# A change to a kernel

A Trainium2 kernel in raw Bass. Each change is traced through the code before it is run; then its result is given, and at the end why.

## The kernel

This version passes the check below. Parts that the changes do not touch are left out, as marked.

~~~python
from contextlib import ExitStack
import concourse.bass as bass
from concourse import mybir
P = 128
G = 5
# ... lines 6 to 19 stand in the diff
JG = 4
EPS = 1e-5
F32 = mybir.dt.float32
BF16 = mybir.dt.bfloat16
I32 = mybir.dt.int32
ALU = mybir.AluOpType
ACT = mybir.ActivationFunctionType
AX = mybir.AxisListType.X
# ... lines 28 to 34 stand in the diff
    NP = largest_divisor(N, 125)
    J = N // NP
    GR = J // JG
    GU = largest_divisor(GR, 5)
    CH = GR // GU
    SPP = largest_divisor(S, 125)
    SK = S // SPP
    NWIN = -(-N // WIN)
    AW = NWIN * WIN + WIN
    NC = -(-N // (GB * P))
# ... lines 45 to 49 left out
    def before(b, r, k):
        return b + (r - k) // R0, (r - k) % R0
    with ExitStack() as ctx:
        def sb(name, shape, dt=F32):
            return ctx.enter_context(nc.sbuf_tensor(name, shape, dt))
        def psum(name, shape):
            return ctx.enter_context(nc.psum_tensor(name, shape, F32))
        def sem(name):
            return ctx.enter_context(nc.semaphore(name))
        def sems(name, ring):
            return [sem(f"{name}{r}") for r in range(ring)]
        h0_dram = nc.dram_tensor("h0_table", [N, D], F32).ap()
        h1_dram = nc.dram_tensor("h1_table", [N, D], F32).ap()
        base_dram = nc.dram_tensor("base_table", [S], I32).ap()
        key_dram = nc.dram_tensor("key_table", [S, 1, P], F32).ap()
        span_dram = nc.dram_tensor("span_table", [S], I32).ap()
        w_ps = psum("w_ps", [P, 2, 3, 512])
        hp_ps = psum("hp_ps", [P, 512])
# ... lines 68 to 74 stand in the diff
        iota_ps, rows_ps = hp_ps[:, 0:WIN], hp_ps[:, WIN:WIN + GB]
        acc = sb("acc", [D, AW])
        x_sb = sb("x_sb", [NP, J * D])
# ... lines 78 to 85 left out
        rel_sb = sb("rel_sb", [P, T])
        base_row, span_row = sb("base_row", [1, S], I32), sb("span_row", [1, S], I32)
        span_max = sb("span_max", [1, 1], I32)
        base_bc = sb("base_bc", [P, S], I32)
        least, most = sb("least", [SPP, SK]), sb("most", [SPP, SK])
        least_i, span_i = sb("least_i", [SPP, SK], I32), sb("span_i", [SPP, SK], I32)
        iota_sb = sb("iota_sb", [P, WIN])
# ... lines 93 to 100 stand in the diff
        si_raw, si_sb = sb("si_raw", [JG * D, JG * D]), sb("si_sb", [JG * D, JG * D])
        idx = sb("idx", [P, R0, G], I32)
# ... lines 103 to 126 stand in the diff
        x_in, dst_in, dstt_in, const_in, part_in = (
            sem(n) for n in ("x_in", "dst_in", "dstt_in", "const_in", "part_in"))
# ... lines 129 to 135 stand in the diff
            "act_staged", "pool_staged", "folded", "added"))
        res_out = sem("res_out")
        si_scaled, feat_staged, turned, turned_copied, si_done, si_added = (
            sem(n) for n in ("si_scaled", "feat_staged", "turned", "turned_copied", "si_done", "si_added"))
        idx0_in, z0_in, ew_in = (sems(n, R0) for n in ("idx0_in", "z0_in", "ew_in"))
        msg0_ready, sum0_ready, acc0_done = sem("msg0_ready"), sem("sum0_ready"), sem("acc0_done")
        keys_in = [sem(f"keys_in{r}") for r in range(PEG)]
        table_padded, table_in, split_act, split_dve = (
# ... lines 144 to 154 stand in the diff
                body(0, s, s)
            with eng.Fori(1, full) as b:
                for r in range(ring):
                    body(b, r, None)
            for s in range(full * ring, S + lag):
                body(s // ring, s % ring, s)
# ... lines 161 to 168 left out
        def stage_columns(op, n, k, js, staged):
            for j in js:
                col = acc[:, 0:N].rearrange("r (p j) -> r j p", p=NP)[:, bass.ds(n * JG + j, 1), :]
                last = op(stage[j * D:(j + 1) * D, k:k + 1], col)
            last.then_inc(staged, 1)
        span_ready = sem("span_ready")
# ... lines 175 to 181 stand in the diff
        block = ctx.enter_context(nc.Block())
        @block.sync
        def _(sp):
            sp.dma_start(x_sb[:], x.rearrange("(p j) d -> p (j d)", p=NP)).then_inc(x_in, 16)
            sp.dma_start(key_part[:], src_pe.rearrange("(p k) e -> p (k e)", p=SPP)).then_inc(part_in, 16)
# ... lines 187 to 193 stand in the diff
                for c in range(CH):
                    sp.wait_ge(h_ready, turn * CH + c + 1)
                    cols = slice(c * J // CH * D, (c + 1) * J // CH * D)
                    sp.dma_start(dram.rearrange("(p j) d -> p (j d)", p=NP)[:, cols], big[0:NP, cols]).then_inc(h_out, 16)
# ... lines 198 to 247 left out
            def wide_loads(layer, loads):
                with if_wide(sp):
                    with sp.Fori(0, S) as n:
                        sp.wait_ge(wide_free[layer], n + 1)
                        for to, of in loads:
                            sp.dma_start(to, of[n]).then_inc(wide_in[layer], 16)
                    sp.wait_ge(wide_free[layer], S + 1)
# ... lines 255 to 273 stand in the diff
            sp.wait_ge(res_out, 16)
        @block.gpsimd
        def _(pool):
            pool.memset(acc[:], 0.0).then_inc(cleared, 1)
            pool.wait_ge(cleared, 1)
            pool.memset(ft_sb[2 * D:], 0.0).then_inc(cleared, 1)
            pool.wait_ge(cleared, 2)
# ... lines 281 to 286 stand in the diff
                    pool.wait_ge(idx_in[r], (b + 1) * 16)
                    if s is None or s >= ring:
                        pool.nop(nofuse=True)
                        pool.wait_ge(used, n - ring + 1)
                    pool.nop(nofuse=True)
                    for u in range(tiles):
                        pool.indirect_dma_start(
# ... lines 294 to 300 stand in the diff
            supertiles(pool, R0, gathers(R0, h0_dram, idx0_in, z0_in, sum0_ready, GT))
            def wide_gathers(layer, rows, loads):
                with if_wide(pool):
                    with pool.Fori(0, S) as n:
                        pool.wait_ge(wide_in[layer], (n + 1) * 16 * loads)
                        pool.nop(nofuse=True)
                        for u in range(G):
                            pool.indirect_dma_start(
                                z[:, 0, u, :], None, rows,
                                bass.IndirectOffsetOnAxis(ap=idx[:, 0, u:u + 1], axis=0)).then_inc(wide_z[layer], 16)
            wide_gathers(0, h0_dram, 2)
            def pool_stages(layer):
                pool.wait_ge((acc0_done, acc1_done)[layer], S)
                with if_wide(pool):
                    pool.wait_ge(wide_free[layer], S + 1)
                def stage_share(n, k, first, g):
                    if not first:
                        pool.wait_ge(folded[layer], n - GU + 1)
                        pool.nop(nofuse=True)
                    stage_columns(pool.tensor_copy, n, k, (3,), pool_staged[layer])
# ... lines 321 to 332 stand in the diff
        def _(act):
            act.wait_ge(var_ready, 1)
# ... lines 335 to 340 stand in the diff
            for t in range(2):
                for h, half in enumerate(table_halves):
                    if t > 0:
                        act.wait_ge(split_dve, h + 1)
                    nc.scalar.activation(flat_parts[:, t, half], table[:, half], ACT.Copy).then_inc(split_act, 1)
            def weigh(b, r, s):
# ... lines 347 to 349 left out
                for u in range(G):
                    if u == GT:
                        act.wait_ge(selected, n + 1)
                    last = nc.scalar.activation(z[:, r, u, :], z[:, r, u, :], ACT.Copy, scale=ew_sb[:, r, u:u + 1])
                last.then_inc(msg0_ready, 1)
            supertiles(act, R0, weigh)
            act.wait_ge(acc0_done, S)
# ... lines 357 to 386 left out
            groups(act, si_copies)
            copy_turned(GR - 1, GU - 1)
            def relu_halves(q):
# ... lines 390 to 421 stand in the diff
        def _(pe):
            def sum0(b, r, s):
                n = b * R0 + r
                k = r % PEG
                if s == 0:
                    pe.wait_ge(split_dve, 4)
                if s is None or s < S:
                    pe.wait_ge(pick_ready, n + 1)
                    if s is None or s >= PEG:
                        pe.wait_ge(selected, n - PEG + 1)
                    for blk in range(GB):
                        for t in range(3):
                            mm = pe.matmul(fold_ps[:, k, 0:NC * D], pick[k][:, blk, :], parts[:, t, :, blk, :],
                                           start=(blk == 0 and t == 0), stop=(blk == GB - 1 and t == 2))
                    mm.then_inc(picked, 1)
                if s is None or s >= 4:
                    v = (r - 4) % R0
                    pe.wait_ge(msg0_ready, n - 3)
                    if s is None or s >= 6:
                        pe.wait_ge(acc0_done, n - 5)
                    for u in range(G):
                        mm = pe.matmul(total0_ps[v % 2], z[:, v, u, :], onehot[:, v, u, :],
                                       start=(u == 0), stop=(u == G - 1))
                    mm.then_inc(sum0_ready, 1)
            supertiles(pe, R0, sum0, lag=4)
            def wide_sums(layer, before, sums):
                with if_wide(pe):
                    with pe.Fori(0, S) as n:
                        before(n)
                        with pe.Fori(0, NWIN) as w:
                            pe.wait_ge(wide_hot[layer], n * NWIN + w + 1)
                            pe.nop(nofuse=True)
                            sums(n * NWIN + w).then_inc(wide_sum[layer], 1)
            def wide_sums0(turn):
                for u in range(G):
                    mm = pe.matmul(total0_ps[0], z[:, 0, u, :], onehot[:, 0, u, :],
# ... lines 458 to 461 left out
            def folds(layer):
                def fold(n, k, first, g):
                    pe.wait_ge(act_staged[layer], n + 1)
                    pe.wait_ge(pool_staged[layer], n + 1)
                    if not first:
                        pe.wait_ge(added[layer], n - GU + 1)
                    pe.matmul(fold_ps[0:NP, k, 0:P], stage[:, k], id_sb[:], start=True, stop=True
                              ).then_inc(folded[layer], 1)
# ... lines 470 to 476 stand in the diff
                          start=True, stop=True).then_inc(si_done, 1)
            def turn(n, k, first, g):
                pe.wait_ge(feat_staged, n + 1)
                if first:
                    pe.wait_ge(added[0], GR)
                else:
                    pe.wait_ge(si_added, n - GU + 1)
                pe.transpose(fold_ps[:, k, 0:NP], feat[0:NP, k], id_sb[0:NP, 0:NP]).then_inc(turned, 1)
# ... lines 485 to 488 left out
            def hidden(r):
                return pe.matmul(hp_ps[:, 0:HALF], w1_sb[:], ft_sb[:, r, :], start=True, stop=True)
            def weights(q, meanwhile=lambda: None):
                for u in (4, 0, 1, 2, 3):
                    if u == 3:
                        meanwhile()
# ... lines 495 to 540 stand in the diff
                hidden(0).then_inc(hidpre_ready, 1)
                pe.wait_ge(hid_ready, n + S + 1)
# ... lines 543 to 552 stand in the diff
        def _(dve):
            def view(t):
                return t[0:NP, 0:J * D].rearrange("p (j d) -> p j d", d=D)
            def centre(first, count, step, ready, at):
                def columns(t):
                    return view(t)[:, bass.ds(first, count), :]
                def column_stats(t):
                    return t[:, bass.ds(first, count)]
                dve.wait_ge(ready, at)
                nc.vector.tensor_reduce(column_stats(st_sum), columns(x_sb), AX, ALU.add).then_inc(norm_step, 1)
                dve.wait_ge(norm_step, step + 1)
                nc.vector.tensor_scalar(column_stats(st_neg), column_stats(st_sum), -1.0 / D, None, ALU.mult
                                        ).then_inc(norm_step, 1)
                dve.wait_ge(norm_step, step + 2)
                nc.vector.tensor_tensor(columns(big), columns(x_sb),
                                        column_stats(st_neg).unsqueeze(2).to_broadcast([NP, count, D]),
                                        ALU.add).then_inc(norm_step, 1)
                dve.wait_ge(norm_step, step + 3)
                nc.vector.tensor_tensor(columns(squares), columns(big), columns(big), ALU.mult).then_inc(norm_step, 1)
            def normalise(turn, step):
                dve.wait_ge(norm_step, step)
                nc.vector.tensor_reduce(st_var[:], view(squares), AX, ALU.add).then_inc(var_step, 1)
                dve.wait_ge(var_step, turn * 2 + 1)
                nc.vector.tensor_scalar(st_eps[:], st_var[:], 1.0 / D, EPS, ALU.mult, ALU.add).then_inc(var_ready, 1)
# ... lines 577 to 579 left out
                for c in range(CH):
                    cols = slice(c * J // CH, (c + 1) * J // CH)
# ... lines 582 to 593 left out
            nc.vector.tensor_reduce(least[:], dst_s, AX, ALU.min).then_inc(reduced, 1)
            nc.vector.tensor_reduce(most[:], dst_s, AX, ALU.max).then_inc(reduced, 1)
# ... lines 596 to 604 left out
            nc.vector.tensor_reduce(span_max[:], span_row[:], AX, ALU.max).then_inc(span_ready, 1)
# ... lines 606 to 613 left out
            def tile_columns(t, n):
                return t[:, bass.ds(n * G, G)]
            def one_hots(n, r, slots):
# ... lines 617 to 625 stand in the diff
                nc.vector.tensor_tensor(at, at, total_ps, ALU.add).then_inc(done, 1)
            def make_pick(n, b, r, s):
                k = r % PEG
                dve.wait_ge(keys_in[k], (b * (R0 // PEG) + r // PEG + 1) * 16)
                if s is None or s >= PEG:
                    dve.wait_ge(picked, n - PEG + 1)
# ... lines 632 to 634 left out
            def select_group(n, b, r):
                k = r % PEG
                done = n * 3
# ... lines 638 to 640 left out
                dve.wait_ge(group_step, done + 1)
# ... lines 642 to 644 left out
                dve.wait_ge(group_step, done + 2)
# ... lines 646 to 648 left out
                dve.wait_ge(group_step, done + 3)
                nc.vector.tensor_reduce(z[:, r, GT, :], group_prod.rearrange("p c d -> p d c"), AX, ALU.add
                                        ).then_inc(selected, 1)
            def layer0(b, r, s):
# ... lines 653 to 655 left out
                if s is None or s < S:
                    make_pick(n, b, r, s)
                if s is None or 3 <= s <= S + 2:
                    bv, v = before(b, r, 3)
                    one_hots(n - 3, v, iota_ps)
                    select_group(n - 3, bv, v)
# ... lines 662 to 670 stand in the diff
                    dve.wait_ge(last_add, S)
                    dve.nop(nofuse=True)
                    dve.engine_nop().then_inc(free, 1)
                    with dve.Fori(0, S) as n:
                        dve.wait_ge(wide_z[layer], (n + 1) * 16 * G)
                        dve.nop(nofuse=True)
                        before(n)
                        rel = tile_columns(rel_sb, n)
                        nc.vector.tensor_scalar(wide_near[:], rel, float(WIN), float(2 * AW), ALU.is_lt, ALU.mult
                                                ).then_inc(stepped, 1)
                        nc.vector.tensor_tensor(wide_dst[:], rel, base_bc[:, bass.ds(n, 1)].to_broadcast([P, G]),
                                                ALU.add).then_inc(stepped, 1)
                        dve.wait_ge(stepped, n * 3 + 2)
                        nc.vector.tensor_tensor(wide_dst[:], wide_dst[:], wide_near[:], ALU.add).then_inc(stepped, 1)
                        dve.wait_ge(stepped, n * 3 + 3)
                        dve.nop(nofuse=True)
                        with dve.Fori(0, NWIN) as w:
                            turn = n * NWIN + w
# ... lines 689 to 694 stand in the diff
                                                    ).then_inc(added, 1)
                            at = acc[:, bass.ds(w * WIN, WIN)]
                            nc.vector.tensor_tensor(at, at, total_ps, ALU.add).then_inc(added, 1)
                            dve.wait_ge(added, turn * 2 + 2)
                            dve.nop(nofuse=True)
                        dve.engine_nop().then_inc(free, 1)
            def wide_messages0(n):
                dve.wait_ge(wide_in[0], (n + 1) * 32)
# ... lines 703 to 707 left out
            def add_folded(layer, n, k):
                dve.wait_ge(folded[layer], n + 1)
                nc.vector.tensor_tensor(group_columns(n), group_columns(n), fold_ps[0:NP, k, 0:JG * D],
                                        ALU.add).then_inc(added[layer], 1)
# ... lines 712 to 717 left out
            def add_si(n, k, first, g):
                dve.wait_ge(si_done, n + 1)
# ... lines 720 to 782 stand in the diff
    import concourse.bacc as bacc
    from concourse.bass_utils import run_bass_kernel_spmd
    a = {k: np.ascontiguousarray(v) for k, v in inputs.items()}
    N, E = a["x"].shape[0], a["src"].shape[0]
    S = E // SUP
    assert S * SUP == E
    w1 = a["L1_gnn_W1"]
    w1_2 = np.zeros((P, P), w1.dtype)
    w1_2[:D, :HID], w1_2[D:2 * D, HID:] = w1, w1
# ... lines 792 to 813 stand in the diff
        "dst_t": a["dst"].reshape(S * G, P).T,
        "ew_t": a["edge_weight"].reshape(S, G, P).transpose(0, 2, 1),
        "sh_t": a["edge_attr_4"].reshape(S, G, P, 4).transpose(0, 2, 1, 3).reshape(S, P, G * 4),
        "ft": a["edge_attr_32"].reshape(S, 2, HALF, D).transpose(0, 1, 3, 2).reshape(S, 2 * D, HALF),
        "w1_2": w1_2, "b1_2": b1_2, "w2_aug": w2_aug, "si_mat": si_mat.reshape(JG * D, JG * D),
# ... lines 819 to 825 stand in the diff
    for name, v in arrays.items():
        v = np.ascontiguousarray(v)
        sent[f"in_{name}"] = v
        args.append(nc.dram_tensor(f"in_{name}", v.shape, mybir.dt.from_np(v.dtype), kind="ExternalInput").ap())
# ... lines 830 to 833 stand in the diff
~~~

## The check

Each version is built for the chip and then run in the instruction-level simulator with its race detector on. The run must end, and the outputs must be finite and agree with the reference within bounds. A version can fail by a data race, a semaphore race, a deadlock, NaN or inf, wrong values, a read of memory that it has not written, or a refusal by the build. The simulator fills memory that was never written with NaN and refuses most reads of bytes that still belong to an earlier tile. The race detector takes semaphore waits and drains, with what follows from them, as order. Queue order serves between TensorE's matmuls and transposes, except in the row-tile case below; on another engine it does not order a compute instruction's write after an earlier compute instruction's read, whatever the distance. It also counts as data races, when nothing orders them, two engines on one PSUM bank and 32-partition quadrant, reads included; two matmuls from different row tiles of one tiling mode into one bank and quadrant; and two Pool instructions in which different Q7 cores both read or both write the same 16 partitions, the cores being counted from each operand's start partition. A wait on an engine's compute instruction covers its earlier compute instructions. Most reads of SBUF or PSUM bytes last written under another tensor's name are refused, padding included.

## Change 1, to the kernel above

~~~diff
--- before.py
+++ after.py
@@ -6,14 +6,15 @@
 SUP = G * P
 HALF = SUP // 2
 WIN = 32
-RING = 4
 R0 = 6
+R1 = 6
 MUL = 8
 D = 4 * MUL
 HID = 64
 BLK = MUL * MUL
 WN = 4 * BLK
-HV = (MUL // 2) * 3 * MUL
+PC = 5 * MUL
+C110 = 3 ** -0.5
 PEG = 3
 GB = 8
 GT = G - 1
@@ -28,7 +29,7 @@
 def largest_divisor(n, most):
     return max(k for k in range(1, most + 1) if n % k == 0)
 def gnn_two_layers(nc, x, src_t, src_pe, dst_flat, dst_t, ew_t, sh_t, ft, w1_2, b1_2, w2_aug, si_mat, iota,
-                   rows, ident, sel, out):
+                   rows, ident, stacked, out):
     N = x.shape[0]
     S = src_t.shape[0]
     T = S * G
@@ -68,7 +69,8 @@
         sc_ps = psum("sc_ps", [P, 512])
         wts_ps = [w_ps[:, q].rearrange("p k n -> p (k n)")[:, 0:G * WN].rearrange("p (g n) -> p g n", g=G)
                   for q in range(2)]
-        sums_ps = sc_ps[:, 0:2 * WIN].rearrange("p (k n) -> p k n", k=2)
+        sums_ps = sc_ps[:, 0:MUL * PC]
+        sums_i = sums_ps.rearrange("p (i c) -> p i c", i=MUL)
         total1_ps = [w_ps[0:D, q, 2, 256:256 + WIN] for q in range(2)]
         fold_ps = w_ps[:].rearrange("p q k n -> p (q k) n")
         total0_ps = [fold_ps[0:D, PEG + q, 0:WIN] for q in range(2)]
@@ -93,8 +95,9 @@
         rows_sb = sb("rows_sb", [P, GB])
         wide_dst, wide_near = sb("wide_dst", [P, G]), sb("wide_near", [P, G])
         id_sb = sb("id_sb", [P, P])
-        sel_sb = sb("sel_sb", [P, 2, D])
-        sums_sb = sb("sums_sb", [P, 2, WIN])
+        stacked_sb = sb("stacked_sb", [P, WIN])
+        reduced_sb = sb("reduced_sb", [P, 2, MUL, 4])
+        one_sb = sb("one_sb", [P, 1])
         w1_sb = sb("w1_sb", [P, P])
         b1_sb = sb("b1_sb", [P, 1])
         w2_sb = sb("w2_sb", [P, WN])
@@ -103,24 +106,24 @@
         ew_sb = sb("ew_sb", [P, R0, G])
         z = sb("z", [P, R0, G, D])
         onehot = sb("onehot", [P, R0, G, WIN])
-        ft_sb = sb("ft_sb", [P, RING, HALF])
-        sh_sb = sb("sh_sb", [P, RING, G, 4])
+        ft_sb = sb("ft_sb", [P, R1, HALF])
+        sh_sb = sb("sh_sb", [P, R1, G, 4])
         hid = sb("hid", [P, 2, SUP])
-        coef = sb("coef", [P, G, MUL + D])
+        coef = sb("coef", [P, 2, G, MUL, 5])
+        near = sb("near", [P, G, WIN])
         vsh = sb("vsh", [P, G, MUL, 3])
         p011 = sb("p011", [P, G, MUL, MUL])
         t011 = sb("t011", [P, G, MUL])
-        p101 = sb("p101", [P, G, MUL, 3 * MUL])
-        prod1 = sb("prod1", [P, 2, G, 2 * MUL, MUL])
-        prod2 = sb("prod2", [P, 2, G, P])
+        prod = sb("prod", [P, 3, G, MUL, PC])
+        tail = sb("tail", [P, 3, G, 3 * MUL])
         parts = stage_flat[:, 0:3 * KD // 2].bitcast(BF16).rearrange("p (t c b d) -> p t c b d", t=3, c=NC, b=GB)
         flat_parts = parts.rearrange("p t c b d -> p t (c b d)")
         table = big[:, 0:KD]
         table_halves = [slice(0, KD // 2), slice(KD // 2, KD)]
-        pick = [t[:, 0:GB * P // 2].bitcast(BF16).rearrange("p (b e) -> p b e", b=GB) for t in (
-            prod1[:, 0].rearrange("p g i o -> p (g i o)"), prod1[:, 1].rearrange("p g i o -> p (g i o)"),
-            prod2[:, 0].rearrange("p g c -> p (g c)"))]
-        group_prod = p101[:].rearrange("p g i c -> p (g i c)")[:, 0:NC * D].rearrange("p (c d) -> p c d", d=D)
+        pick = [prod[:, t].rearrange("p g i c -> p (g i c)")[:, 0:GB * P // 2].bitcast(BF16).rearrange(
+            "p (b e) -> p b e", b=GB) for t in range(PEG)]
+        group_prod = prod[:, 0].rearrange("p g i c -> p (g i c)")[:, GB * P // 2:GB * P // 2 + NC * D].rearrange(
+            "p (c d) -> p c d", d=D)
         key = feat
         key_part, key_low = sb("key_part", [SPP, SK * P], I32), sb("key_low", [SPP, SK * P])
         group_id, group_hot = sb("group_id", [P, 1], I32), sb("group_hot", [P, NC])
@@ -129,7 +132,7 @@
         key_cut, key_out, consts_ready = sem("key_cut"), sem("key_out"), sem("consts_ready")
         reduced, table_ready, tab_out, tab_in, rel_ready = (
             sem(n) for n in ("reduced", "table_ready", "tab_out", "tab_in", "rel_ready"))
-        cleared, ones_set, pads_set = sem("cleared"), sem("ones_set"), sem("pads_set")
+        cleared, ones_set = sem("cleared"), sem("ones_set")
         norm_step, var_step, var_ready, std_ready, h_ready, h_out = (
             sem(n) for n in ("norm_step", "var_step", "var_ready", "std_ready", "h_ready", "h_out"))
         act_staged, pool_staged, folded, added = ([sem(f"{n}{layer}") for layer in (0, 1)] for n in (
@@ -144,11 +147,12 @@
             sem(n) for n in ("table_padded", "table_in", "split_act", "split_dve"))
         pick_ready, picked, group_step, selected = (
             sem(n) for n in ("pick_ready", "picked", "group_step", "selected"))
-        idx1_in, z1_in, sh_in, ft_in = (sems(n, RING) for n in ("idx1_in", "z1_in", "sh_in", "ft_in"))
+        idx1_in, z1_in, sh_in, ft_in = (sems(n, R1) for n in ("idx1_in", "z1_in", "sh_in", "ft_in"))
         hidpre_ready, hid_ready, wts_ready, wts_used = (
             sem(n) for n in ("hidpre_ready", "hid_ready", "wts_ready", "wts_used"))
-        prod_step, msg1_ready, sum1_ready, sum1_copied, total1_ready, acc1_done = (
-            sem(n) for n in ("prod_step", "msg1_ready", "sum1_ready", "sum1_copied", "total1_ready", "acc1_done"))
+        coef_ready, hot1_ready, near_ready = (sem(n) for n in ("coef_ready", "hot1_ready", "near_ready"))
+        prod_step, msg1_ready, sum1_ready, sum1_reduced, acc1_done = (
+            sem(n) for n in ("prod_step", "msg1_ready", "sum1_ready", "sum1_reduced", "acc1_done"))
         def supertiles(eng, ring, body, lag=0):
             full = S // ring
             for s in range(ring):
@@ -175,7 +179,7 @@
         wide_free, wide_in, wide_z = ([sem(f"{n}{layer}") for layer in (0, 1)] for n in ("wide_free", "wide_in", "wide_z"))
         wide_step, wide_hot, wide_sum = ([sem(f"{n}{layer}") for layer in (0, 1)] for n in ("wide_step", "wide_hot", "wide_sum"))
         wide_added = [sem("wide_added0"), sem("wide_added1")]
-        wide_partial, wide_copied = sem("wide_partial"), sem("wide_copied")
+        wide_partial, wide_reduced = sem("wide_partial"), sem("wide_reduced")
         def if_wide(eng):
             eng.wait_ge(span_ready, 1)
             return eng.If(eng.value_load(span_max[0:1, 0:1], min_val=0, max_val=N - 1) >= WIN)
@@ -187,7 +191,7 @@
             sp.dma_start(dst_sb[:],
                          dst_flat.rearrange("(p e) -> p e", p=SPP)).then_inc(dst_in, 16)
             sp.dma_start(rel_sb[:].bitcast(I32), dst_t).then_inc(dstt_in, 16)
-            for to, of in ((iota_sb, iota), (rows_sb, rows), (id_sb, ident), (sel_sb, sel), (w1_sb, w1_2), (b1_sb, b1_2),
+            for to, of in ((iota_sb, iota), (rows_sb, rows), (id_sb, ident), (stacked_sb, stacked), (w1_sb, w1_2), (b1_sb, b1_2),
                            (w2_sb, w2_aug), (si_raw, si_mat)):
                 sp.dma_start(to[:], of).then_inc(const_in, 16)
             def store_features(turn, dram):
@@ -255,19 +259,19 @@
             wide_loads(0, [(idx[:, 0, :], src_t), (ew_sb[:, 0, :], ew_t)])
             store_features(1, h1_dram)
             def load1(b, r, s):
-                n = b * RING + r
-                if s is not None and s < RING:
+                n = b * R1 + r
+                if s is not None and s < R1:
                     sp.wait_ge(z0_in[r], uses(r) * 16 * GT)
                 else:
                     sp.wait_ge(z1_in[r], b * 16 * G)
                 sp.dma_start(idx[:, r, :], src_t[n]).then_inc(idx1_in[r], 16)
-                if s is None or s >= RING:
-                    sp.wait_ge(hidpre_ready, n - RING + 1)
+                if s is None or s >= R1:
+                    sp.wait_ge(hidpre_ready, n - R1 + 1)
                 sp.dma_start(ft_sb[0:2 * D, r, :], ft[n]).then_inc(ft_in[r], 16)
-                if s is None or s >= RING:
-                    sp.wait_ge(msg1_ready, n - RING + 1)
+                if s is None or s >= R1:
+                    sp.wait_ge(msg1_ready, n - R1 + 1)
                 sp.dma_start(sh_sb[:, r].rearrange("p g c -> p (g c)"), sh_t[n]).then_inc(sh_in[r], 16)
-            supertiles(sp, RING, load1)
+            supertiles(sp, R1, load1)
             wide_loads(1, [(idx[:, 0, :], src_t), (ft_sb[0:2 * D, 0, :], ft), (sh_sb[:, 0].rearrange("p g c -> p (g c)"), sh_t)])
             sp.wait_ge(added[1], GR)
             sp.dma_start(out.rearrange("(p j) d -> p (j d)", p=NP), x_sb[:]).then_inc(res_out, 16)
@@ -281,6 +285,8 @@
             pool.memset(hid[HID:], 0.0).then_inc(cleared, 1)
             pool.wait_ge(cleared, 3)
             pool.memset(hid[HID:HID + 1], 1.0).then_inc(ones_set, 1)
+            pool.wait_ge(ones_set, 1)
+            pool.memset(one_sb[:], 1.0).then_inc(ones_set, 1)
             def gathers(ring, rows, idx_in, z_in, used, tiles):
                 def gather(b, r, s):
                     n = b * ring + r
@@ -294,7 +300,7 @@
                             z[:, r, u, :], None, rows,
                             bass.IndirectOffsetOnAxis(ap=idx[:, r, u:u + 1], axis=0)).then_inc(z_in[r], 16)
                 return gather
-            pool.wait_ge(ones_set, 1)
+            pool.wait_ge(ones_set, 2)
             pool.nop(nofuse=True)
             pool.wait_ge(h_out, 16 * CH)
             pool.memset(table[:, N // P * D:KD], 0.0).then_inc(table_padded, 1)
@@ -321,12 +327,10 @@
                 groups(pool, stage_share)
             pool_stages(0)
             pool.wait_ge(folded[0], GR)
-            pool.memset(prod2[:, :, :, HV + 3 * MUL:P], 0.0).then_inc(pads_set, 1)
-            pool.wait_ge(pads_set, 1)
             pool.memset(acc[:], 0.0).then_inc(cleared, 1)
             pool.wait_ge(h_out, 32 * CH)
             pool.nop(nofuse=True)
-            supertiles(pool, RING, gathers(RING, h1_dram, idx1_in, z1_in, msg1_ready, G))
+            supertiles(pool, R1, gathers(R1, h1_dram, idx1_in, z1_in, msg1_ready, G))
             wide_gathers(1, h1_dram, 3)
             pool_stages(1)
         @block.scalar
@@ -335,6 +339,8 @@
             nc.scalar.activation(st_std[:], st_eps[:], ACT.Sqrt).then_inc(std_ready, 1)
             act.wait_ge(const_in, 16 * 8)
             nc.scalar.activation(si_sb[:], si_raw[:], ACT.Copy, scale=MUL ** -0.5).then_inc(si_scaled, 1)
+            w2_110 = w2_sb[:].rearrange("p (i c) -> p i c", i=MUL)[:, :, 0:MUL]
+            nc.scalar.activation(w2_110, w2_110, ACT.Copy, scale=C110)
             nc.scalar.activation(iota_ps, iota_sb[:], ACT.Copy).then_inc(consts_ready, 1)
             nc.scalar.activation(rows_ps, rows_sb[:], ACT.Copy).then_inc(consts_ready, 1)
             act.wait_ge(table_in, 16 * (4 + (N % P > 0)))
@@ -390,32 +396,45 @@
                 nc.scalar.activation(hid[0:HID, q, 0:HALF], hp_ps[0:HID, 0:HALF], ACT.Relu, bias=b1_sb[0:HID])
                 nc.scalar.activation(hid[0:HID, q, HALF:SUP], hp_ps[HID:P, 0:HALF], ACT.Relu,
                                      bias=b1_sb[HID:P]).then_inc(hid_ready, 1)
-            def copy_sums():
-                return nc.scalar.activation(sums_sb[:], sums_ps, ACT.Copy)
+            def scale_rows(n, r, q):
+                for u in range(G):
+                    last = nc.scalar.activation(coef[:, q, u, :, 1:5], z[:, r, u, :].rearrange("p (i c) -> p i c", c=4),
+                                                ACT.Copy, scale=sh_sb[:, r, u, 0:1])
+                last.then_inc(coef_ready, 1)
             def relu(b, r, s):
-                n = b * RING + r
-                if s is None or s >= 3:
-                    act.wait_ge(sum1_ready, n - 2)
-                    copy_sums().then_inc(sum1_copied, 1)
-                if s is not None and s >= S:
-                    return
+                n = b * R1 + r
+                q = r % 2
                 if s == 0:
-                    act.wait_ge(ones_set, 1)
+                    act.wait_ge(ones_set, 2)
                 act.wait_ge(hidpre_ready, n + 1)
                 if s is None or s >= 2:
                     act.wait_ge(wts_ready, n - 1)
-                relu_halves(r % 2)
-            supertiles(act, RING, relu, lag=3)
+                relu_halves(q)
+                if s is None or s >= 1:
+                    act.wait_ge(hot1_ready, n)
+                for u in range(G):
+                    last = nc.scalar.activation(near[:, u, :], iota_sb[:], ACT.Abs, scale=-1.0,
+                                                bias=rel_sb[:, bass.ds(n * G + u, 1)])
+                last.then_inc(near_ready, 1)
+                act.wait_ge(z1_in[r], (b + 1) * 16 * G)
+                act.wait_ge(sh_in[r], (b + 1) * 16)
+                if s is None or s >= 2:
+                    act.wait_ge(wts_used, n - 1)
+                scale_rows(n, r, q)
+                act.wait_ge(near_ready, n + 1)
+                nc.scalar.activation(onehot[:, r], near[:], ACT.Relu, scale=-1.0, bias=one_sb[:]).then_inc(hot1_ready, 1)
+            supertiles(act, R1, relu)
             act.wait_ge(acc1_done, S)
             with if_wide(act):
                 with act.Fori(0, S) as n:
                     act.wait_ge(hidpre_ready, n + S + 1)
                     act.nop(nofuse=True)
                     relu_halves(0)
-                    with act.Fori(0, NWIN) as w:
-                        act.wait_ge(wide_partial, n * NWIN + w + 1)
-                        act.nop(nofuse=True)
-                        copy_sums().then_inc(wide_copied, 1)
+                    act.wait_ge(wide_z[1], (n + 1) * 16 * G)
+                    act.nop(nofuse=True)
+                    act.wait_ge(wide_in[1], (n + 1) * 48)
+                    act.nop(nofuse=True)
+                    scale_rows(n + S, 0, 0)
                 act.wait_ge(wide_free[1], S + 1)
             act_stages(act_staged[1], folded[1])
         @block.tensor
@@ -470,7 +489,7 @@
                 groups(pe, fold)
             folds(0)
             pe.wait_ge(si_scaled, 1)
-            pe.wait_ge(ones_set, 1)
+            pe.wait_ge(ones_set, 2)
             def self_interaction(n, k):
                 pe.wait_ge(turned_copied, n + 1)
                 pe.matmul(fold_ps[0:NP, k, P:2 * P], stage[:, k], si_sb[:],
@@ -495,46 +514,57 @@
                     mm = pe.matmul(wts_ps[q][:, u, :], hid[:, q, u * P:(u + 1) * P], w2_sb[:],
                                    start=True, stop=True)
                 return mm
-            def window_sums(r):
+            def window_sums(r, v):
+                quarter = MUL * PC // 4
+                def columns(u):
+                    return prod[:, v, u].rearrange("p i c -> p (i c)")
+                def part(k):
+                    return slice(k * WIN, (k + 1) * WIN)
+                for u in range(G - 1):
+                    pe.matmul(sums_ps[part(u), :], onehot[:, r, u, :], columns(u), start=True, stop=False)
                 for u in range(G):
-                    pe.matmul(sums_ps[:, 0, :], prod1[:, r % 2, u].rearrange("p i o -> p (i o)"),
-                              onehot[:, r, u, :], start=(u == 0), stop=(u == G - 1))
-                for u in range(G):
-                    mm = pe.matmul(sums_ps[:, 1, :], prod2[:, r % 2, u, :], onehot[:, r, u, :],
-                                   start=(u == 0), stop=(u == G - 1))
+                    pe.matmul(sums_i[part(u % 4), 0, 2 * MUL:PC], onehot[:, r, u, :], tail[:, v, u, :],
+                              start=False, stop=False)
+                for k in range(4):
+                    cols = slice(k * quarter, (k + 1) * quarter)
+                    mm = pe.matmul(sums_ps[part(k), cols], onehot[:, r, G - 1, :], columns(G - 1)[:, cols],
+                                   start=False, stop=True)
                 return mm
-            def product_sums(q):
-                for blk in range(2):
-                    mm = pe.matmul(total1_ps[q], sel_sb[:, blk, :], sums_sb[:, blk, :], start=(blk == 0), stop=(blk == 1))
-                return mm
+            def fold_sums(k, q):
+                return pe.matmul(total1_ps[q], reduced_sb[:, k].rearrange("p o c -> p (o c)"), stacked_sb[:],
+                                 start=True, stop=True)
             def edge_layer(b, r, s):
-                n = b * RING + r
-                if s is None or s >= 3:
-                    v = (r - 3) % RING
-                    pe.wait_ge(msg1_ready, n - 2)
-                    window_sums(v).then_inc(sum1_ready, 1)
-                def totals():
-                    if s is None or s >= 3:
-                        pe.wait_ge(sum1_copied, n - 2)
-                        if s is None or s >= 4:
-                            pe.wait_ge(acc1_done, n - 3)
-                        product_sums((r - 3) % 2).then_inc(total1_ready, 1)
-                if s is None or 1 <= s <= S:
-                    q = (r - 1) % 2
-                    if s == 1:
-                        pe.wait_ge(si_added, GR)
-                    pe.wait_ge(hid_ready, n)
-                    if s is None or s >= 3:
-                        pe.wait_ge(wts_used, n - 2)
-                    weights(q, totals).then_inc(wts_ready, 1)
-                else:
-                    totals()
+                n = b * R1 + r
+                q = (r - 1) % 2
                 if s is None or s < S:
                     pe.wait_ge(ft_in[r], (b + 1) * 16)
                     if s is None or s >= 1:
                         pe.wait_ge(hid_ready, n)
                     hidden(r).then_inc(hidpre_ready, 1)
-            supertiles(pe, RING, edge_layer, lag=3)
+                if s == 1:
+                    pe.wait_ge(si_added, GR)
+                if s is None or 1 <= s <= S:
+                    pe.wait_ge(hid_ready, n)
+                if s is None or 3 <= s <= S + 2:
+                    pe.wait_ge(wts_used, n - 2)
+                if s is not None and s >= S + 3:
+                    pe.wait_ge(acc1_done, n - 7)
+                def total():
+                    if s is None or s >= 6:
+                        pe.wait_ge(sum1_reduced, n - 5)
+                        return fold_sums(r % 2, q)
+                if s is None or 1 <= s <= S:
+                    weights(q, total).then_inc(wts_ready, 1)
+                elif s > S:
+                    total().then_inc(wts_ready, 1)
+                if s is None or 3 <= s <= S + 2:
+                    v = (r - 3) % R1
+                    pe.wait_ge(msg1_ready, n - 2)
+                    pe.wait_ge(hot1_ready, n - 2)
+                    if s is None or s >= 4:
+                        pe.wait_ge(sum1_reduced, n - 3)
+                    window_sums(v, v % 3).then_inc(sum1_ready, 1)
+            supertiles(pe, R1, edge_layer, lag=6)
             def wide_weights(n):
                 pe.wait_ge(wide_in[1], (n + 1) * 48)
                 pe.nop(nofuse=True)
@@ -543,10 +573,10 @@
                 pe.nop(nofuse=True)
                 weights(0).then_inc(wts_ready, 1)
             def wide_sums1(turn):
-                window_sums(0).then_inc(wide_partial, 1)
-                pe.wait_ge(wide_copied, turn + 1)
+                window_sums(0, 0).then_inc(wide_partial, 1)
+                pe.wait_ge(wide_reduced, turn + 1)
                 pe.nop(nofuse=True)
-                return product_sums(1)
+                return fold_sums(0, 0)
             wide_sums(1, wide_weights, wide_sums1)
             folds(1)
         @block.vector
@@ -617,9 +647,9 @@
                 return nc.vector.tensor_tensor(
                     onehot[:, r], slots.unsqueeze(1).to_broadcast([P, G, WIN]),
                     tile_columns(rel_sb, n).unsqueeze(2).to_broadcast([P, G, WIN]), ALU.is_equal)
-            def take_sums(n, s, ready, done, total_ps):
-                base = dve.value_load(base_row[0:1, bass.ds(n, 1)], min_val=0, max_val=N - 1)
-                dve.wait_ge(ready, n + 1)
+            def first_column(n):
+                return dve.value_load(base_row[0:1, bass.ds(n, 1)], min_val=0, max_val=N - 1)
+            def take_sums(n, s, base, done, total_ps):
                 if s is None or s >= 1:
                     dve.wait_ge(done, n)
                 at = acc[:, bass.ds(base, WIN)]
@@ -662,9 +692,11 @@
                 if s is None or s >= 5:
                     if s == 5:
                         dve.wait_ge(cleared, 1)
-                    take_sums(n - 5, None if s is None else s - 5, sum0_ready, acc0_done, total0_ps[(r - 5) % 2])
+                    base = first_column(n - 5)
+                    dve.wait_ge(sum0_ready, n - 4)
+                    take_sums(n - 5, None if s is None else s - 5, base, acc0_done, total0_ps[(r - 5) % 2])
             supertiles(dve, R0, layer0, lag=5)
-            def wide_supertiles(layer, before, last_add, total_ps):
+            def wide_supertiles(layer, before, last_add, total_ps, between=lambda turn: None):
                 free, stepped, hot, summed = wide_free[layer], wide_step[layer], wide_hot[layer], wide_sum[layer]
                 added = wide_added[layer]
                 with if_wide(dve):
@@ -689,6 +721,7 @@
                             nc.vector.tensor_tensor(
                                 onehot[:, 0], iota_sb[:].unsqueeze(1).to_broadcast([P, G, WIN]),
                                 wide_dst[:].unsqueeze(2).to_broadcast([P, G, WIN]), ALU.is_equal).then_inc(hot, 1)
+                            between(turn)
                             dve.wait_ge(summed, turn + 1)
                             dve.nop(nofuse=True)
                             nc.vector.tensor_scalar(wide_dst[:], wide_dst[:], float(-WIN), None, ALU.add
@@ -720,63 +753,79 @@
                 nc.vector.tensor_tensor(group_columns(n), group_columns(n), fold_ps[0:NP, k, P:P + JG * D],
                                         ALU.add).then_inc(si_added, 1)
             groups(dve, add_si)
-            STEPS = 6
-            def products(n, r, q, meanwhile):
+            STEPS = 4
+            def reduce_sums(k):
+                nc.vector.tensor_reduce(reduced_sb[:, k, :, 0],
+                                        sums_i[:, :, 0:2 * MUL].rearrange("p i (b o) -> p o i b", b=2),
+                                        mybir.AxisListType.XY, ALU.add)
+                return nc.vector.tensor_reduce(reduced_sb[:, k, :, 1:4].rearrange("p o m -> p m o"),
+                                               sums_i[:, :, 2 * MUL:PC].rearrange("p i (m o) -> p m o i", m=3),
+                                               AX, ALU.add)
+            def products(n, r, q, v, ready, take, reduce):
                 def step(i):
                     dve.wait_ge(prod_step, n * STEPS + i)
-                wts = wts_ps[q]
-                s_in, v_in = z[:, r, :, 0:MUL], z[:, r, :, MUL:D]
-                sh0, sh1 = sh_sb[:, r, :, 0:1], sh_sb[:, r, :, 1:4]
-                nc.vector.tensor_tensor(vsh[:], v_in.rearrange("p g (i m) -> p g i m", m=3),
-                                        sh1.unsqueeze(2).to_broadcast([P, G, MUL, 3]), ALU.mult).then_inc(prod_step, 1)
-                nc.vector.tensor_tensor(coef[:, :, MUL:], z[:, r], sh0.to_broadcast([P, G, D]),
+                wts = w_ps[:, q].rearrange("p k n -> p (k n)")[:, 0:G * WN].rearrange("p (e c) -> p e c", c=4 * MUL)
+                cf = coef[:, q].rearrange("p g i c -> p (g i) c")
+                pr = prod[:, v].rearrange("p g i c -> p (g i) c")
+                z_g = z[:, r].rearrange("p g (i c) -> p g i c", c=4)
+                z_s = z[:, r].rearrange("p g (i c) -> p (g i) c", c=4)[:, :, 0:1]
+                sh1 = sh_sb[:, r, :, 1:4]
+                nc.vector.tensor_tensor(vsh[:], z_g[:, :, :, 1:4], sh1.unsqueeze(2).to_broadcast([P, G, MUL, 3]),
                                         ALU.mult).then_inc(prod_step, 1)
-                meanwhile()
                 step(1)
-                nc.vector.tensor_reduce(coef[:, :, 0:MUL], vsh[:], AX, ALU.add).then_inc(prod_step, 1)
-                dve.wait_ge(wts_ready, n + 1)
-                nc.vector.tensor_tensor(p011[:], wts[:, :, 2 * BLK:3 * BLK].rearrange("p g (i o) -> p g i o", i=MUL),
-                                        s_in.unsqueeze(3).to_broadcast([P, G, MUL, MUL]), ALU.mult).then_inc(prod_step, 1)
+                nc.vector.tensor_reduce(cf[:, :, 0], vsh[:].rearrange("p g i m -> p (g i) m"), AX, ALU.add
+                                        ).then_inc(prod_step, 1)
+                dve.wait_ge(wts_ready, ready)
+                nc.vector.tensor_tensor(p011[:].rearrange("p g i o -> p (g i) o"), wts[:, :, 2 * MUL:3 * MUL],
+                                        z_s.to_broadcast([P, G * MUL, MUL]), ALU.mult).then_inc(prod_step, 1)
+                take()
+                dve.wait_ge(coef_ready, n + 1)
+                nc.vector.tensor_tensor(pr[:, :, 2 * MUL:PC].rearrange("p e (m o) -> p e m o", m=3),
+                                        wts[:, :, 3 * MUL:4 * MUL].unsqueeze(2).to_broadcast([P, G * MUL, 3, MUL]),
+                                        cf[:, :, 2:5].unsqueeze(3).to_broadcast([P, G * MUL, 3, MUL]), ALU.mult)
                 step(2)
-                coef_v = coef[:, :, 2 * MUL:].rearrange("p g (i m) -> p g i m", m=3)
-                for m in range(3):
-                    last = nc.vector.tensor_tensor(
-                        p101[:, :, :, m * MUL:(m + 1) * MUL],
-                        wts[:, :, 3 * BLK:].rearrange("p g (i o) -> p g i o", i=MUL),
-                        coef_v[:, :, :, m:m + 1].to_broadcast([P, G, MUL, MUL]), ALU.mult)
-                last.then_inc(prod_step, 1)
+                nc.vector.tensor_tensor(pr[:, :, 0:2 * MUL].rearrange("p e (b o) -> p e b o", b=2),
+                                        wts[:, :, 0:2 * MUL].rearrange("p e (b o) -> p e b o", b=2),
+                                        cf[:, :, 0:2].unsqueeze(3).to_broadcast([P, G * MUL, 2, MUL]), ALU.mult
+                                        ).then_inc(wts_used, 1)
                 step(3)
-                nc.vector.tensor_tensor(
-                    prod1[:, q], wts[:, :, 0:2 * BLK].rearrange("p g (i o) -> p g i o", o=MUL),
-                    coef[:, :, 0:2 * MUL].unsqueeze(3).to_broadcast([P, G, 2 * MUL, MUL]),
-                    ALU.mult).then_inc(wts_used, 1)
-                step(4)
                 nc.vector.tensor_reduce(t011[:], p011[:].rearrange("p g i o -> p g o i"), AX, ALU.add
                                         ).then_inc(prod_step, 1)
-                step(5)
-                nc.vector.tensor_tensor(prod2[:, q, :, 0:HV].rearrange("p g (i c) -> p g i c", i=MUL // 2),
-                                        p101[:, :, 0:MUL // 2], p101[:, :, MUL // 2:], ALU.add)
-                step(6)
-                nc.vector.tensor_tensor(prod2[:, q, :, HV:HV + 3 * MUL].rearrange("p g (m o) -> p g m o", m=3),
+                reduce()
+                step(4)
+                nc.vector.tensor_tensor(tail[:, v].rearrange("p g (m o) -> p g m o", m=3),
                                         t011[:].unsqueeze(2).to_broadcast([P, G, 3, MUL]),
                                         sh1.unsqueeze(3).to_broadcast([P, G, 3, MUL]), ALU.mult).then_inc(msg1_ready, 1)
             def layer1(b, r, s):
-                n = b * RING + r
-                if s == 0:
-                    dve.wait_ge(pads_set, 1)
+                n = b * R1 + r
+                q = r % 2
+                if s == 5:
+                    dve.wait_ge(cleared, 4)
+                base = first_column(n - 5) if s is None or s >= 5 else None
+                def take():
+                    if base is not None:
+                        take_sums(n - 5, None if s is None else s - 5, base, acc1_done, total1_ps[q])
+                def reduce():
+                    if s is None or 3 <= s <= S + 2:
+                        dve.wait_ge(sum1_ready, n - 2)
+                        reduce_sums((r - 3) % 2).then_inc(sum1_reduced, 1)
                 if s is None or s < S:
                     dve.wait_ge(z1_in[r], (b + 1) * 16 * G)
                     dve.wait_ge(sh_in[r], (b + 1) * 16)
-                    products(n, r, r % 2, lambda: one_hots(n, r, iota_sb[:]))
-                if s is None or s >= 1:
-                    if s == 1:
-                        dve.wait_ge(cleared, 4)
-                    take_sums(n - 1, None if s is None else s - 1, total1_ready, acc1_done, total1_ps[(r - 1) % 2])
-            supertiles(dve, RING, layer1, lag=1)
+                    products(n, r, q, r % 3, n + 1, take, reduce)
+                else:
+                    reduce()
+                    dve.wait_ge(wts_ready, n + 1)
+                    take()
+            supertiles(dve, R1, layer1, lag=5)
             def wide_messages1(n):
                 dve.wait_ge(wide_in[1], (n + 1) * 48)
-                products(n + S, 0, 0, lambda: None)
-            wide_supertiles(1, wide_messages1, acc1_done, total1_ps[1])
+                products(n + S, 0, 0, 0, n + S + 6, lambda: None, lambda: None)
+            def wide_reduce(turn):
+                dve.wait_ge(wide_partial, turn + 1)
+                dve.nop(nofuse=True)
+                reduce_sums(0).then_inc(wide_reduced, 1)
+            wide_supertiles(1, wide_messages1, acc1_done, total1_ps[0], wide_reduce)
             groups(dve, lambda n, k, first, g: add_folded(1, n, k))
 def kernel(**inputs):
     import numpy as np
@@ -792,22 +841,17 @@
     b1_2 = np.concatenate([a["L1_gnn_b1"], a["L1_gnn_b1"]])[:, None]
     w2 = np.concatenate([a["L1_gnn_W2"], a["L1_gnn_b2"][None]]).reshape(HID + 1, 4, BLK)
     w2_aug = np.zeros((P, WN), w2.dtype)
-    w2_aug[:HID + 1] = w2[:, [3, 0, 1, 2]].reshape(HID + 1, WN)
+    w2_aug[:HID + 1] = w2[:, [3, 0, 1, 2]].reshape(HID + 1, 4, MUL, MUL).transpose(0, 2, 1, 3).reshape(HID + 1, WN)
     si_mat = np.zeros((JG, D, JG, D), w1.dtype)
     for j in range(JG):
-        si_mat[j, :MUL, j, :MUL] = a["L1_gnn_si_w0"]
+        si_mat[j, 0::4, j, 0::4] = a["L1_gnn_si_w0"]
         for m in range(3):
-            si_mat[j, MUL + m::3, j, MUL + m::3] = a["L1_gnn_si_w1"]
-    alpha, c110 = 0.25, 3 ** -0.5
-    sel = np.zeros((P, 2, D), np.float32)
-    for i in range(2 * MUL):
-        for o in range(MUL):
-            sel[i * MUL + o, 0, o] = alpha * (c110 if i < MUL else 1.0)
-    for c in range(HV + 3 * MUL):
-        m, o = divmod(c % (3 * MUL), MUL)
-        sel[c, 1, MUL + 3 * o + m] = alpha
+            si_mat[j, 1 + m::4, j, 1 + m::4] = a["L1_gnn_si_w1"]
+    alpha = 0.25
+    stacked = np.tile(alpha * np.eye(WIN, dtype=np.float32), (P // WIN, 1))
+    order = np.concatenate([np.arange(MUL)[:, None], MUL + np.arange(3 * MUL).reshape(MUL, 3)], axis=1).reshape(D)
     arrays = {
-        "x": a["x"],
+        "x": a["x"][:, order],
         "src_t": a["src"].reshape(S, G, P).transpose(0, 2, 1),
         "src_pe": a["src"].reshape(S, G, P)[:, G - 1],
         "dst_flat": a["dst"],
@@ -819,7 +863,7 @@
         "iota": np.tile(np.arange(WIN, dtype=np.float32), (P, 1)),
         "rows": np.arange(GB * P, dtype=np.float32).reshape(GB, P).T,
         "ident": np.eye(P, dtype=np.float32),
-        "sel": sel,
+        "stacked": stacked,
     }
     nc = bacc.Bacc("TRN2", target_bir_lowering=False, num_devices=1)
     sent, args = {}, []
@@ -830,4 +874,4 @@
     args.append(nc.dram_tensor("out_0", (N, D), F32, kind="ExternalOutput").ap())
     gnn_two_layers(nc, *args)
     r = run_bass_kernel_spmd(nc, [sent], core_ids=[0])
-    return r.results[0]["out_0"]
+    return r.results[0]["out_0"][:, np.argsort(order)]
~~~

### Trace

**1. Hunks in order.**
- Constants: `RING`=4 becomes `R1`=6; `PC`=40 and `C110` are new, `HV` goes.
- PSUM: `sums_ps` is 320 columns of `sc_ps`, four quadrants. `total1_ps` stays in bank 2 of each `w_ps` half.
- SBUF: `stacked_sb`, `reduced_sb` (2 slots), `one_sb`, `near`, `prod` (3 slots), `tail` (3) are new; `coef` now has 2 slots. `pick` and `group_prod` now alias `prod`.
- Semaphores: `coef_ready`, `hot1_ready`, `near_ready`, `sum1_reduced` and `wide_reduced` are new; `pads_set`, `sum1_copied`, `total1_ready` and `wide_copied` go.
- SP and Pool: six-slot rings; `one_sb` memset.
- ACT: scales `w2_110`, builds `near`, `coef`, `onehot`.
- PE: `window_sums` by column tile, `fold_sums`, lag 6.
- DVE: new `products`, `reduce_sums`, lag 5, wide hook.
- Host: permuted x, W2 and si matrices, output unpermuted.

**2. Aliases.** `prod[:, t]` holds 5·8·40 = 1600 fp32. A pick takes 512; `group_prod` takes 512 to 512+NC·32. They do not overlap. Growth is about 10 KiB per partition, and J, N and S are not printed, so the space total cannot be formed.

**3. Does `one_sb` have its bytes before ACT reads them?** Pool waits `ones_set` 1, then `pool.memset(one_sb[:], 1.0).then_inc(ones_set, 1)`. ACT at s=0 waits `ones_set` 2. The in-place `w2_110` scaling precedes later ACT increments; PE reaches `weights` only after `hid_ready`, which covers it. `const_in` still counts eight loads. Closed.

**4. Layout values.** Each i owns 32 weight columns, paths 110, 000, 011, 101. `cf[0:2]` = (v·sh1, s·sh0) meets columns 0:16, `p011` takes 16:24, the vector part takes 24:32 against `cf[2:5]`. C110 scales exactly `[:, :, 0:MUL]`, and `stacked` carries alpha. Integer `rel` gives relu(1−|rel−iota|) = one-hot. The permutation is undone on output. Values close.

**5. `window_sums` and has_written.** Each quadrant k gets its first matmul with `start=True` over all 320 columns, u=0..3. The tails add to i=0, columns 16:40, and u=4 is split into four 80-column quarters. The Trainium skill's PSUM page makes the zero region bank × quadrant, so the four starts do not disturb each other. K is 128 everywhere, so no row tiles differ. Sound. Before refilling, PE waits `sum1_reduced` ≥ n−3, the reduce of supertile n−4. Closed.

**6. `total1_ps` against weights.** PE trip n folds supertile n−6 into half (n−1)%2. The former occupant is n−8, taken in DVE trip n−3, before that trip's `wts_used`. PE waits `wts_used` ≥ n−2, or `acc1_done` ≥ n−7 from s=S+3. DVE trip n takes n−5 after `wts_ready` ≥ n+1, PE trip n+1's increment. PE and DVE are therefore ordered on that bank. Closed.

**7. `prod` and `tail` slots.** DVE trip n writes slot n%3, whose reader is `window_sums` of n−3 in PE trip n. The DVE wait `wts_ready` ≥ n+1 ends PE trip n+1's weights, after that read. Closed. `prod_step` counts four per trip: vsh, reduce, p011, t011, matching `STEPS = 4`; `step(1)` covers the earlier trip's reads of `coef` and `t011`.

**8. ACT.** `near` waits `hot1_ready` ≥ n before rewrite and `near_ready` before use. `coef` slot q was last read in products n−2, covered by `wts_used` ≥ n−1. `onehot` slot r was read for n−6 in PE trip n−3; `hidpre_ready` ≥ n+1 is later. SP's `sh_sb` reload waits `msg1_ready`, which follows DVE's `coef_ready` wait and so covers ACT's reads. Closed.

**9. `reduced_sb` in the steady state.** DVE trip n reduces supertile n−3 into slot (n−3)%2. The previous tenant is n−5. Its reader is `fold_sums(r % 2, q)` in PE trip n+1. Before `reduce()`, `products` has executed `dve.wait_ge(wts_ready, ready)` with ready = n+1. The increment rides the last weights matmul of PE trip n+1, after the fold at u==3. Example: n=10 writes supertile 7 into slot 1; supertile 5 was folded in PE trip 11, and DVE waited for 11. Ordered.

**10. Does the same hold in the drain, where `products` is not called?** The branch runs:
`reduce()`
`dve.wait_ge(wts_ready, n + 1)`
`take()`
The reduce comes before the wait. Take s=S:
- `reduce()` waits `sum1_ready` ≥ S−2, incremented by `window_sums` of S−3 at the end of PE trip S, then writes `reduced_sb` slot (S−3)%2.
- Supertile S−5 has that same parity. It is folded at PE trip S+1, where k=(S+1)%2, the same slot.
- The last `wts_ready` wait DVE made was for S, in trip S−1. That covers only PE trip S's fold, of supertile S−6, in the other slot.

**11. Could anything else order it?** PE trip S+1 waits `wts_used` ≥ S−1 and `sum1_reduced` ≥ S−4, both met before DVE trip S. The fold therefore does not wait for the new reduce. The new reduce waits only for a matmul before the fold. `take()` and `acc1_done` for S−5 come later in DVE's stream. With S=12: DVE writes supertile 9 into slot 1 after `sum1_ready` 10, while PE trip 13 reads supertile 7 from slot 1. A read and a write of the same SBUF bytes on two engines have no order. At s=S+1 it repeats: supertile S−2 overwrites S−4's slot before `wts_ready` S+2. `supertiles` always issues s=S through `for s in range(full * ring, S + lag)`, so every input reaches it.

**12. Remaining places.** Counts in the drain match: PE increments `wts_ready` S+5 times, DVE's last wait is S+5, and the wide path continues at S+6. No wait cycle appears: PE trip n+1 needs `sum1_reduced` ≥ n−4, given in DVE trip n−2. The wide path reduces between `wide_partial` and `wide_reduced`, so its single slot is ordered.

**13. Weighing.** The steady loop closes through `wts_ready` ≥ n+1 ahead of `reduce()`. The drain reverses these two, leaving PE's read of `reduced_sb` unordered with DVE's overwrite. This missing order exists on every schedule; wrong sums would be only its consequence if timing is unlucky. The forecast is a data race on `reduced_sb` in the last trips of layer 1.

Verdict before the run: it fails with a data race (chance of passing: 5 in 100).

### Result

The version failed with a data race.

~~~text
RaceCondition: Single-core race (core 0)
WRITE(reduced_sb) without proper synchronization with prior op READ(reduced_sb) which is PE instruction #30670, but this WRITE is only synchronized with PE instructions through #30669.
Prior Instruction I-3391 :  PE Matmult wait:S[sum1_reduced]>=621 out=[dt.float32@w_ps_set+2816:[[3072, 32], [1, 32]]] in=[dt.float32@stacked_sb_set:[[32, 128], [1, 32]], dt.float32@reduced_sb_set:[[64, 128], [1, 32]]] start_tensor_calc=True stop_tensor_calc=True tile_size=(128, 32) tile_position=(0, 0)  update:S[wts_ready]++1
Current Instruction I-4911 : DVE TensorReduce wait:S[sum1_ready]>=623 out=[dt.float32@reduced_sb_set:[[64, 128], [4, 8]]] in=[dt.float32@sc_ps_set:[[512, 128], [1, 8], [40, 8], [8, 2]]] op=AluOpType.add axis=AxisListType.XY 
  F
~~~

## Trying a fix

Steps 10 and 11 found this fault: DVE's `sum1_ready` ≥ 623 is trip S = 625, and PE's `sum1_reduced` ≥ 621 is trip 626, folding supertile 620 while 622 overwrites slot 0. The drain must wait for `wts_ready` before `reduce()`, as `products` does.

~~~diff
--- before.py
+++ after.py
@@ -815,6 +815,6 @@
                     products(n, r, q, r % 3, n + 1, take, reduce)
                 else:
+                    dve.wait_ge(wts_ready, n + 1)
                     reduce()
-                    dve.wait_ge(wts_ready, n + 1)
                     take()
             supertiles(dve, R1, layer1, lag=5)
~~~

`wts_ready` ≥ n+1 covers PE trip n+1's fold, the last reader of the slot. The new risk is a deadlock: that fold needs `sum1_reduced` ≥ n-4 from DVE trip n-2, and PE trip n's `window_sums` needs n-3 from trip n-1, so no cycle closes. All counts and the space total stay. A second fault hidden behind this one, likely in the wide path or the final stages, is the remaining doubt. Chance of passing: 87 in 100.

The patched version passed the check.

The patched version passed, which confirms the reordered drain and its forecast of no deadlock for the check's input; it was not run on a chip. The patch cures the fault: the fold's own increment now precedes the overwrite. No wait is added and nothing of the change is undone. It gives up only the drain's freedom to reduce supertile n−3 while PE still folds n−5. The printed code shows no second place to mend.

## Why change 1 failed

The deciding rule is in the message: a write must be synchronized with the earlier read of the same bytes. A wait that covers only an earlier matmul on PE does not cover the fold.

Before the change this slot pair did not exist: ACT copied the sums into `sums_sb`, after a wait on `sum1_ready`. PE raised that count in `window_sums`, which it issued after the previous `product_sums`, so the wait covered the last read of the bytes.

A chip is exposed too, because the Trainium skill's architecture page calls unsynced concurrent access to the same memory a real hazard between independent engines. Whether its timing would corrupt a sum is not run.

The trace in hindsight. Steps 10 and 11 decided it, and the run reported the pair that they predict. Step 4's one-hot claim rests on left-out lines that make `rel_sb`, and its path names on an unseen reference. Step 2 left the space total open. The patched version, which differs only in the order of the drain, settles these for the check: the build fits and the values agree. It also supports the closures in steps 5 to 8 and the absence of a deadlock in step 12. What step 12 says of the wide path rests on the reading alone.

To carry over. When a pipelined loop has a separate drain branch, check that each slot overwrite there still comes after the wait which protects it in the steady body, or after another that covers the slot's last read, since that wait may sit inside a helper the drain skips.
